# A change to a kernel

A Trainium2 kernel in raw Bass. Each change is traced through the code before it is run; then its result is given, and at the end why.

## The inputs

From the reference program:

~~~python
kernel_name = 'mk_xattn_ffn_d2_seqx_r8_266f6f'
~~~

The reference program's inputs, by name, type and shape:

~~~text
x: float32 [16, 56, 512]
ctx_4096: float32 [16, 1500, 512]
L0_xattn_conv_w: float32 [1, 2, 7]
L0_xattn_bn_gamma: float32 [1]
L0_xattn_bn_beta: float32 [1]
L0_ffn_router_w: float32 [512, 16]
L0_ffn_router_b: float32 [16]
L0_ffn_router_bias: float32 [16]
L0_ffn_ew1: float32 [16, 512, 128]
L0_ffn_eb1: float32 [16, 128]
L0_ffn_ew2: float32 [16, 512, 128]
L0_ffn_eb2: float32 [16, 128]
L0_ffn_ew3: float32 [16, 128, 512]
L0_ffn_eb3: float32 [16, 512]
L0_ffn_sw1: float32 [512, 256]
L0_ffn_sb1: float32 [256]
L0_ffn_sw2: float32 [512, 256]
L0_ffn_sb2: float32 [256]
L0_ffn_sw3: float32 [256, 512]
L0_ffn_sb3: float32 [512]
L1_xattn_Wq: float32 [512, 512]
L1_xattn_bq: float32 [512]
L1_xattn_Wk: float32 [512, 512]
L1_xattn_bk: float32 [512]
L1_ffn_W_base: float32 [512, 512]
L1_ffn_b_base: float32 [512]
L1_ffn_W_gate: float32 [8, 512]
L1_ffn_W_thr: float32 [512]
L1_ffn_b_thr: float32 [1]
L1_ffn_A_w: float32 [8, 16, 512]
L1_ffn_B_w: float32 [8, 512, 16]
~~~

## The kernel

This version passes the check below. Parts that the changes do not touch are left out, as marked.

~~~python
from contextlib import ExitStack
import concourse.bass as bass
from concourse import mybir
F32 = mybir.dt.float32
F32R = mybir.dt.float32r
I32 = mybir.dt.int32
BF16 = mybir.dt.bfloat16
ALU = mybir.AluOpType
ACT = mybir.ActivationFunctionType
AX = mybir.AxisListType
P = 128
BIG = 3.4028235e38
EPS = 1e-5
class Chain:
    def __init__(self, eng, sem, base=0):
        self.eng, self.sem, self.base, self.n = eng, sem, base, 0
    def step(self, ins):
        self.n += 1
        return ins.then_inc(self.sem, 1)
    def settle(self):
        self.eng.wait_ge(self.sem, self.base + self.n)
    def link(self, ins):
        self.step(ins)
        self.settle()
def bass_xattn_ffn_layers(nc, A, out):
    x_dram, ctx_dram = A["x"], A["ctx_4096"]
    B, C, D = x_dram.shape
    S = ctx_dram.shape[1]
    KD = D // P
    SP = 125
    SJ = S // SP
    SG = SJ // 4
    GW = 4 * SP
    R = 64
    T = B // 2
    TOK = B * R
    TOPK = 34
    NS = 40
    E, INTER = A["L0_ffn_ew1"].shape[0], A["L0_ffn_ew1"].shape[2]
    ES = E + 2
    GR = 4
    E1, RK = A["L1_ffn_A_w"].shape[0], A["L1_ffn_A_w"].shape[1]
    SCALE = float(D) ** -0.5
    ctx = ExitStack()
    with ctx:
        def sb(name, shape, dt=F32):
            return ctx.enter_context(nc.sbuf_tensor(name, shape, dt))
        def sem(name):
            return ctx.enter_context(nc.semaphore(name))
        PS = [ctx.enter_context(nc.psum_tensor(f"bank{i}", [P, 512], F32)) for i in range(3, 8)]
        PS3 = ctx.enter_context(nc.psum_tensor("banks012", [P, 3, 512], F32))
        bank = [PS3[:, 0, :], PS3[:, 1, :], PS3[:, 2, :]] + [t[:, :] for t in PS]
# ... lines 53 to 71 left out
        FT = work[:, 0:4 * 2 * GW].rearrange("p (s a n) -> p s a n", s=4, a=2)
# ... lines 73 to 134 left out
        STEPS = KD * SG
        with nc.sbuf_tensor("slots123", [P, 3 * SJ * D], F32) as slots123:
# ... lines 137 to 139 left out
        with ExitStack() as parts:
            def split_parts(name, width):
                return [parts.enter_context(nc.sbuf_tensor(f"{name}_{part}", [P, width], F32R)) for part in ("high", "low")]
# ... lines 143 to 151 left out
        h_parts = [a[:, :] for a in h2]
        names = """bf_ready searched rows_loaded sums_done partial_ready counts_done cmp_done dve_s pool_sel sel_ready flag_ready fb_tp_done fb_evac dve_fb dve_red pool_cr pool_over full_ready fsum_done fb_done wait_over act_over zeroed bias_loaded x_loaded const_loaded w_loaded ctx_loaded tp_done tp_evac ctxT_free
            ln_var ln_root ln_ready lnT_done lnT_evac pre_done pre_evac ph1 conv_in bn_a bn_b bn_c sig_in sig_out
            attT delta_ready delta_done delta_added router_done gates_ready gateT_done gateT_evac
            y0_done y_added wexp_loaded wexp_used h_done silu_done hT_ready y_done dve_ln dve_p1 dve_conv
# ... lines 157 to 164 left out
        def pairs_hw(t):
            return pair2[:, t * P:(t + 1) * P]
        block = ctx.enter_context(nc.Block())
        @block.sync
        def _(sp):
            sp.wait_ge(s["zeroed"], 1)
            for j in range(2):
                sp.dma_start(xnat[R * j:R * j + C, :, :],
# ... lines 173 to 177 left out
            def ctx_load(b, p):
                sp.dma_start(slot[p][0:SP], ctx_dram[b].rearrange("(j p) d -> p j d", p=SP)).then_inc(ctx_loaded[p], 16)
# ... lines 180 to 194 left out
            def load(dst, src):
                sp.dma_start(dst, src).then_inc(s["rows_loaded"], 16)
# ... lines 197 to 203 left out
            def expert_load(n, sl, e=None, h=None):
                if not (isinstance(n, int) and n < 2):
                    sp.wait_ge(s["w_split"], n - 1)
                if h is None:
                    w1, w2, w3d = A["L0_ffn_ew1"][e], A["L0_ffn_ew2"][e], A["L0_ffn_ew3"][e]
                else:
                    c = slice(h * INTER, (h + 1) * INTER)
                    w1, w2, w3d = A["L0_ffn_sw1"][:, c], A["L0_ffn_sw2"][:, c], A["L0_ffn_sw3"][c, :]
                sp.dma_start(w12[sl][:, 0], w1.rearrange("(k p) n -> p k n", p=P)).then_inc(wexp_loaded[sl], 16)
                sp.dma_start(w12[sl][:, 1], w2.rearrange("(k p) n -> p k n", p=P)).then_inc(wexp_loaded[sl], 16)
                sp.dma_start(w3[sl], w3d).then_inc(wexp_loaded[sl], 16)
            sp.wait_ge(s["pre_evac"], PRE_ACT)
            for m, v in enumerate((A["L0_ffn_sb3"], A["L1_ffn_b_base"])):
                sp.dma_start(bias_bc[:, m, :], v.rearrange("(a n) -> a n", a=1).broadcast_to([P, D])).then_inc(s["bias_loaded"], 16)
            for h in range(2):
                expert_load(h, h, h=h)
            with sp.Fori(0, E // 2) as i:
                for p in range(2):
                    expert_load(2 * i + p + 2, p, e=2 * i + p)
            sp.wait_ge(s["conv_in"], 1)
            def cslot_load(b, n, h):
                src = ctx_dram[b].rearrange("(j p) d -> p j d", p=SP)
                j = slice(h * SJ // 2, (h + 1) * SJ // 2)
                sp.dma_start(slot[n][0:SP, j], src[:, j]).then_inc(cslot_loaded[n], 16)
            for n in range(4):
                if n == 1:
                    sp.wait_ge(s["experts_done"], 1)
                for h in range(2):
                    cslot_load(n, n, h)
            with sp.Fori(0, T // 2 - 1) as i:
                for p in range(2):
                    for h in range(2):
                        sp.wait_ge(s[("o_half", "o_done")[h]], 2 * i + p + 1 + 2 * h)
                        for a in range(2):
                            cslot_load(4 * i + 2 * p + a + 4, 2 * p + a, h)
            for t in range(T):
                sp.wait_ge(s["fin_added"], t + 1)
                for j in range(2):
                    sp.dma_start(out[2 * t + j], xnat[R * j:R * j + C, t, :]).then_inc(s["stored"], 16)
            sp.wait_ge(s["stored"], 32 * T)
        @block.gpsimd
        def _(pool):
            pool.memset(xnat[:, :, :], 0.0).then_inc(s["zeroed"], 1)
            pool.memset(ones[:, :], 1.0).then_inc(s["zeroed"], 1)
            pool.memset(cpad[:, :, :], 0.0).then_inc(s["zeroed"], 1)
            pool.wait_ge(s["lnT_evac"], T)
            pool.memset(crucial, 0.0).then_inc(s["zeroed"], 1)
            pool.sem_inc(s["pool_sel"], 2)
            pool.wait_ge(s["zeroed"], 4)
            def split(b, p):
                pool.wait_ge(s["sel_ready"], b + 1)
                pool.sem_inc(s["pool_over"], 1)
                cols = bass.ds(b * R, C)
                pool.tensor_tensor(crucial[:, :, cols], sel[p][:, :, :], xnT[:, :, cols], ALU.mult).then_inc(s["pool_cr"], 1)
                pool.wait_ge(s["pool_cr"], b + 1)
                pool.sem_inc(s["pool_over"], 1)
                pool.tensor_tensor(xnT[:, :, cols], xnT[:, :, cols], crucial[:, :, cols], ALU.subtract).then_inc(s["pool_sel"], 1)
            with pool.Fori(0, T) as i:
                for p in range(2):
                    split(2 * i + p, p)
            def weights_low(n, p):
                pool.wait_ge(s["wh_done"], n + 1)
                pool.sem_inc(s["pool_over"], 1)
                pool.tensor_tensor(w2[p][1][:, :], wexp[p], w2[p][0][:, :].bitcast(F32), ALU.subtract).then_inc(s["w_split"], 1)
            weights_low(0, 0)
            weights_low(1, 1)
            pool.wait_ge(s["bias_loaded"], 32)
            for stage, which in ((2, 0), (4, 1)):
                pool.wait_ge(s["ln_ready"], stage * T)
                for t in range(T):
                    pool.tensor_tensor(xnat[:, t, :], xnat[:, t, :], bias_bc[:, which, :], ALU.add).then_inc(s["pool_bias"], 1)
                if which == 0:
                    with pool.Fori(0, E // 2) as i:
                        for p in range(2):
                            weights_low(2 * i + p + 2, p)
                    pool.wait_ge(s["q_evac"], 2 * KD)
                    pool.wait_ge(s["qbk_done"], 1)
                    with pool.Fori(0, T // 2) as i:
                        for p in range(2):
                            pool.wait_ge(s["o_done"], 2 * i + p + 1)
                            pool.tensor_copy(qring[:, p], qT[:, :, bass.ds((2 * i + p) * P, P)]).then_inc(s["q_ring"], 1)
        @block.scalar
        def _(act):
            def load(dst, src):
                act.dma_start(dst, src).then_inc(s["w_loaded"], 16)
            def row(a):
                return a.rearrange("(a n) -> a n", a=1)
            act.sem_inc(s["tp_evac"], 4)
            def ln_root(stage):
                act.wait_ge(s["ln_var"], stage + 1)
                act.activation(lns[:, :], lnv[:, :], ACT.Sqrt).then_inc(s["ln_root"], 1)
            def ln_evac(stage, parts=False):
                for t in range(T):
                    act.wait_ge(s["lnT_done"], stage * T + t + 1)
                    if parts:
                        act.activation(x_parts[0][:, :, t * P:(t + 1) * P],
                                       bank[4 + t % 4].rearrange("p (k n) -> p k n", k=KD), ACT.Copy).then_inc(s["xh_done"], 1)
                    act.activation(xnT[:, :, t * P:(t + 1) * P],
                                   bank[4 + t % 4].rearrange("p (k n) -> p k n", k=KD), ACT.Copy).then_inc(s["lnT_evac"], 1)
            def evac(b, p, g):
                act.wait_ge(s["tp_done"], b * KD * SG + g + 1)
                act.activation(ctxT[p][:, g // SG, (g % SG) * GW:(g % SG + 1) * GW],
                               bank[g % 4][:, 0:GW], ACT.Copy).then_inc(s["tp_evac"], 1)
            def search(b, p, last=False):
                for hp in range(8):
                    act.wait_ge(s["sums_done"], b * 8 + hp + 1)
                    act.activation(partial[hp % 2][0:SP, :], bank[4 + hp % 2][0:SP, 0:2 * P], ACT.Copy).then_inc(s["partial_ready"], 1)
                    if not last:
                        if hp == 0 and not (isinstance(b, int) and b == 0):
                            act.wait_ge(s["cmp_done"], b * 16)
                        for g in NEXT[hp]:
                            evac(b + 1, 1 - p, g)
            for g in range(KD * SG):
                evac(0, 0, g)
            ln_root(0)
            ln_evac(0)
            load(wq, A["L1_xattn_Wq"].rearrange("(k p) n -> p k n", p=P))
            load(wk, A["L1_xattn_Wk"].rearrange("(k p) n -> p k n", p=P))
            load(wb, A["L1_ffn_W_base"].rearrange("(k p) n -> p k n", p=P))
            load(aw, A["L1_ffn_A_w"].rearrange("e r d -> (e r) d"))
            for c in range(KD):
                load(bw[:, c, :].rearrange("p (e r) -> p e r", e=E1),
                     A["L1_ffn_B_w"][:, c * P:(c + 1) * P, :].rearrange("e p r -> p e r"))
            load(rw[:, :, :], A["L0_ffn_router_w"].rearrange("(k p) n -> p k n", p=P))
            load(eb3[:, :], A["L0_ffn_eb3"])
            load(rb_bc[:, 0, :], row(A["L0_ffn_router_b"]).broadcast_to([P, E]))
            load(rb_bc[:, 1, :], row(A["L0_ffn_router_bias"]).broadcast_to([P, E]))
            load(cw_bc[:, 0:14], A["L0_xattn_conv_w"].rearrange("a c k -> a (c k)").broadcast_to([P, 14]))
            load(cw_bc[:, 14:15], row(A["L0_xattn_bn_gamma"]).broadcast_to([P, 1]))
            load(cw_bc[:, 15:16], row(A["L0_xattn_bn_beta"]).broadcast_to([P, 1]))
            load(bthr_bc[:, :], row(A["L1_ffn_b_thr"]).broadcast_to([P, 1]))
            search(0, 0)
            with act.Fori(0, T - 1) as i:
                for p in range(2):
                    search(2 * i + 1 + p, 1 - p)
            search(B - 1, 1, last=True)
            act.wait_ge(s["flag_ready"], 1)
            with act.If(act.value_load(flag[0:1, 0:1], min_val=0, max_val=1) > 0):
                act.sem_inc(s["fb_evac"], 4)
                with act.Fori(0, T) as i:
                    for p in range(2):
                        act.wait_ge(s["ctxT_free"], 2 * i + p + 1)
                        for g in range(KD * SG):
                            act.wait_ge(s["fb_tp_done"], (2 * i + p) * KD * SG + g + 1)
                            act.activation(ctxT[p][:, g // SG, (g % SG) * GW:(g % SG + 1) * GW],
                                           bank[g % 4][:, 0:GW], ACT.Copy).then_inc(s["fb_evac"], 1)
            n = [0]
            def pre(dst, src):
                act.activation(dst, src, ACT.Copy).then_inc(s["pre_evac"], 1)
            def pre_wait():
                n[0] += 1
                act.wait_ge(s["pre_done"], n[0])
                return bank[4 + (n[0] - 1) % 4]
            b = pre_wait()
            pre(agT[:, :, 0:P], b.rearrange("p (k n) -> p k n", k=KD))
            b = pre_wait()
            pre(bT[:, :], b)
            act.wait_ge(s["searched"], 1)
            for k in range(KD):
                b = pre_wait()
                pre(wbT[:, k, :], b)
            b = pre_wait()
            pre(cols12[:, :], b[:, 0:12])
            pre(b12[:, 0, :], b[:, 16:16 + ES])
            pre(b12[:, 1, :], b[:, 48:48 + ES])
            pre(agT[:, :, P:P + E1], b[:, 80:80 + KD * E1].rearrange("p (k n) -> p k n", k=KD))
            pre(agT[:, :, P + E1], b[:, 0:4])
            for k in range(KD):
                b = pre_wait()
                pre(mq[:, k, :], b)
            act.wait_ge(s["bn_c"], 1)
            act.activation(sm[:, 4:5], sm[:, 3:4], ACT.Sqrt).then_inc(s["sig_out"], 1)
            act.wait_ge(s["sig_in"], 1)
            act.activation(zc[:, :], zc[:, :], ACT.Sigmoid).then_inc(s["sig_out"], 1)
            b = pre_wait()
            pre(uv[:, :, :], b[:, 0:8].rearrange("p (m k) -> p m k", m=2))
            pre(bqk[:, 5:6], b[:, 8:9])
            def weights_high(sl, turn):
                act.wait_ge(wexp_loaded[sl], turn * 48)
                act.activation(w2[sl][0][:, :], wexp[sl], ACT.Copy).then_inc(s["wh_done"], 1)
            weights_high(0, 1)
            weights_high(1, 1)
            ln_root(1)
            ln_evac(1, True)
            act.wait_ge(s["gates_ready"], 1)
            act.activation(lg2[:, :, :], lg[:, :, :], ACT.Exp).then_inc(s["logits_exp"], 1)
            def hidden(n, h, e):
                cols = slice(h * 512, (h + 1) * 512)
                act.wait_ge(s["h_done"], 2 * n + h + 1)
                act.sem_inc(s["act_over"], 1)
                act.activation(silu[h], bank[2 * h], ACT.Silu,
                               bias=b12[:, 0, e]).then_inc(s["silu_done"], 1)
                act.wait_ge(s["hT_ready"], 2 * n + h + 1)
                act.activation(h_parts[0][:, cols], hT[:, cols], ACT.Copy).then_inc(s["hh_done"], 1)
            def expert(n, e, e_next, sl, turn, more=True):
                hidden(n, 1, e)
                if more:
                    hidden(n + 1, 0, e_next)
                    act.wait_ge(s["y_done"], (n + 1) * T)
                    weights_high(sl, turn)
            def col(e):
                return bass.ds(e, 1)
            hidden(0, 0, slice(0, 1))
            expert(0, slice(0, 1), slice(1, 2), 0, 2)
            with act.Fori(0, E // 2 - 1) as i:
                for p in range(2):
                    n = 2 * i + p + 1
                    expert(n, col(n), col(n + 1), 1 - p, i + 2 + p)
            n = E - 1
            expert(n, slice(n, n + 1), slice(n + 1, n + 2), 1, E // 2 + 1)
            hidden(E, 1, slice(E, E + 1))
            hidden(E + 1, 0, slice(E + 1, E + 2))
            hidden(E + 1, 1, slice(E + 1, E + 2))
            ln_root(2)
            ln_evac(2)
            for y in range(2 * KD):
                act.wait_ge(s["q_done"], y + 1)
                act.activation(qT[:, y // 2, (y % 2) * 512:(y % 2 + 1) * 512], bank[4 + y % 4], ACT.Identity,
                               bias=uv[:, 1, y // 2:y // 2 + 1]).then_inc(s["q_evac"], 1)
            def f_evac(pair, e):
                act.wait_ge(s["ft_done"], pair * 2 * STEPS + 2 * e + 1)
                act.wait_ge(s["s_done"], pair * STEPS + e + 1)
                act.activation(FT[:, e % 4, 0, :], bank[3 + 2 * (e % 2)][:, 0:GW], ACT.Copy).then_inc(s["ft_act"], 1)
            def attention(pair, last=False):
                for e in range(4, STEPS):
                    f_evac(pair, e)
                if not last:
                    for e in range(2):
                        f_evac(pair + 1, e)
                act.wait_ge(s["neg_bias"], pair + 1)
                act.activation(probs.rearrange("p (g n) -> p g n", g=SG), PS3[:, :, 0:GW], ACT.Exp,
                               bias=am[:, 2:3], scale=SCALE, accum_out=am[:, 3:4]).then_inc(s["exp_done"], 1)
                if not last:
                    for e in range(2, 4):
                        f_evac(pair + 1, e)
                for g in range(SG):
                    act.wait_ge(s["pt_done"], pair * SG + g + 1)
                    act.activation(probsT[0:SP, 4 * g:4 * g + 4, :], bank[3 + g][0:SP, :].rearrange("p (j n) -> p j n", j=4),
                                   ACT.Copy).then_inc(s["pt_evac"], 1)
            for e in range(4):
                f_evac(0, e)
            with act.Fori(0, T - 1) as i:
                attention(i)
            attention(T - 1, last=True)
            ln_root(3)
            ln_evac(3)
            act.wait_ge(s["w_ready"], 1)
            act.activation(lg2[:, :, 0:9], lg[:, :, 0:9], ACT.Exp).then_inc(s["exp9"], 1)
            for t in range(2):
                act.wait_ge(s["hwT_done"], t + 1)
                act.activation(hT[:, t * 512:(t + 1) * 512], bank[2 + t], ACT.Copy).then_inc(s["hwT_evac"], 1)
        @block.tensor
        def _(pe):
            pe.sem_inc(s["o_done"], 2)
            pe.sem_inc(s["s_done"], 4)
            def mm(o, l, r, first, last):
                return pe.matmul(o, l, r, start=first, stop=last)
            def ln_turn(stage):
                for t in range(T):
                    pe.wait_ge(s["ln_ready"], stage * T + t + 1)
                    if t >= 4:
                        pe.wait_ge(s["lnT_evac"], stage * T + t - 3)
                    for k in range(KD):
                        ins = pe.transpose(bank[4 + t % 4][:, k * P:(k + 1) * P], normed[:, t, k * P:(k + 1) * P], ident[:, :])
                    ins.then_inc(s["lnT_done"], 1)
            pe.wait_ge(s["const_loaded"], 64)
            def turn_ctx(b, p, g):
                pe.wait_ge(s["tp_evac"], b * KD * SG + g + 1)
                for q in range(4):
                    ins = pe.transpose(bank[g % 4][:, q * SP:(q + 1) * SP],
                                       slot[p][0:SP, 4 * (g % SG) + q, (g // SG) * P:(g // SG + 1) * P], ident[0:SP, 0:SP])
                ins.then_inc(s["tp_done"], 1)
            def search(b, p, nxt=None, last=False):
                for hp in range(8):
                    h = hp % 2
                    ahead = [] if last else NEXT[hp]
                    for j in range(2):
                        if j == 1 and ahead:
                            if hp == 0:
                                pe.wait_ge(ctx_loaded[1 - p], nxt * 16)
                            turn_ctx(b + 1, 1 - p, ahead[0])
                        pe.wait_ge(s["cmp_done"], b * 16 + hp * 2 + j + 1)
                        for q in range(SJ):
                            ins = pe.matmul(bank[4 + h][0:SP, j * P:(j + 1) * P], above[2 * h + j][:, q * SP:(q + 1) * SP],
                                            identb[:, :], start=q == 0, stop=q == SJ - 1)
                    ins.then_inc(s["sums_done"], 1)
                    pe.wait_ge(s["partial_ready"], b * 8 + hp + 1)
                    for j in range(2):
                        ins = pe.matmul(bank[6 + h][:, j:j + 1], partial[h][0:SP, j * P:(j + 1) * P], onesb[0:SP, 0:1],
                                        start=True, stop=True)
                    ins.then_inc(s["counts_done"], 1)
                    for g in ahead[1:]:
                        turn_ctx(b + 1, 1 - p, g)
            pe.wait_ge(ctx_loaded[0], 16)
            for g in range(KD * SG):
                turn_ctx(0, 0, g)
            ln_turn(0)
            pe.wait_ge(s["bf_ready"], 2)
            search(0, 0, 1)
            with pe.Fori(0, T - 1) as i:
                for p in range(2):
                    search(2 * i + 1 + p, 1 - p, i + 2)
            search(B - 1, 1, last=True)
            pe.wait_ge(s["full_ready"], 1)
            mm(bank[4][0:1, 0:1], ones[:, 0:1], fsum[:, :], True, True).then_inc(s["fsum_done"], 1)
            pe.wait_ge(s["flag_ready"], 1)
            with pe.If(pe.value_load(flag[0:1, 0:1], min_val=0, max_val=1) > 0):
                with pe.Fori(0, T) as i:
                    for p in range(2):
                        pe.wait_ge(fb_loaded[p], (i + 1) * 16)
                        for g in range(KD * SG):
                            pe.wait_ge(s["fb_evac"], (2 * i + p) * KD * SG + g + 1)
                            for q in range(4):
                                ins = pe.transpose(bank[g % 4][:, q * SP:(q + 1) * SP],
                                                   slot[p][0:SP, 4 * (g % SG) + q, (g // SG) * P:(g // SG + 1) * P], ident[0:SP, 0:SP])
                            ins.then_inc(s["fb_tp_done"], 1)
            n = [0]
            freed = [0, 0, 0, 0]
            def job(evacs, build):
                if n[0] >= 4:
                    pe.wait_ge(s["pre_evac"], freed[n[0] % 4])
                build(bank[4 + n[0] % 4]).then_inc(s["pre_done"], 1)
                n[0] += 1
                job.total += evacs
                freed[(n[0] - 1) % 4] = job.total
            job.total = 0
            def j_rows(b):
                pe.transpose(b[:, 0:12], rows12, ident[0:12, 0:12])
                for m in range(2):
                    pe.transpose(b[:, 16 + 32 * m:16 + 32 * m + ES], b12rows[:, m, :], ident[0:ES, 0:ES])
                for k in range(KD):
                    ins = pe.transpose(b[:, 80 + k * E1:80 + (k + 1) * E1], gaterows[:, k * P:(k + 1) * P], ident[0:E1, 0:E1])
                return ins
            def j_aw(b):
                for k in range(KD):
                    ins = pe.transpose(b[:, k * P:(k + 1) * P], aw[:, k * P:(k + 1) * P], ident[:, :])
                return ins
            def j_bw(b):
                for c in range(KD):
                    ins = pe.transpose(b[:, c * P:(c + 1) * P], bw[:, c, :], ident[:, :])
                return ins
            def j_wb(k):
                def build(b):
                    for c in range(KD):
                        ins = pe.transpose(b[:, c * P:(c + 1) * P], wb[:, c, k * P:(k + 1) * P], ident[:, :])
                    return ins
                return build
            def j_mq(x):
                def build(b):
                    for k in range(KD):
                        ins = mm(b, wq[:, k, x * P:(x + 1) * P], wk[:, k, :], k == 0, k == KD - 1)
                    return ins
                return build
            def j_uv(b):
                for m, (w, at) in enumerate(((wq, 4), (wk, 8))):
                    for x in range(KD):
                        for k in range(KD):
                            mm(b[:, 4 * m + x:4 * m + x + 1], w[:, k, x * P:(x + 1) * P], cols12[:, at + k:at + k + 1],
                               k == 0, k == KD - 1)
                pe.wait_ge(s["pre_cc"], 1)
                return mm(b[:, 8:9], ones[:, :], bqk[:, 4:5], True, True)
            pe.wait_ge(s["w_loaded"], W_LOADS * 16)
            job(1, j_aw)
            job(1, j_bw)
            for k in range(KD):
                job(1, j_wb(k))
            pe.wait_ge(s["rows_loaded"], ROW_LOADS * 16)
            job(5, j_rows)
            for k in range(KD):
                job(1, j_mq(k))
            pe.wait_ge(s["pre_evac"], PRE_ACT - 2)
            pe.wait_ge(s["conv_in"], 1)
            for ch in range(2):
                ins = pe.transpose(bank[4][:, ch * P:(ch + 1) * P], st[:, ch].rearrange("p k a b -> p (k a b)"), ident[:, :])
            ins.then_inc(s["bn_a"], 1)
            pe.wait_ge(s["bn_b"], 1)
            mm(bank[5][:, 0:1], pathmean[:, :], sm[:, 0:1], True, True).then_inc(s["bn_a"], 1)
            pe.wait_ge(s["bn_b"], 2)
            mm(bank[5][:, 1:2], pathmean[:, :], sm[:, 2:3], True, True).then_inc(s["bn_a"], 1)
            pe.wait_ge(s["sig_out"], 2)
            pe.transpose(bank[6][:, 0:P], zc[:, :], ident[:, :]).then_inc(s["attT"], 1)
            job(2, j_uv)
            assert job.total == PRE_ACT
            pe.wait_ge(s["delta_ready"], 1)
            for t in range(T):
                if t >= 4:
                    pe.wait_ge(s["delta_added"], t - 3)
                for k in range(KD):
                    ins = pe.transpose(bank[t % 4][:, k * P:(k + 1) * P], xnT[:, k, t * P:(t + 1) * P], ident[:, :])
                ins.then_inc(s["delta_done"], 1)
            ln_turn(1)
            pe.wait_ge(s["lnT_evac"], 2 * T)
            for t in range(T):
                for k in range(KD):
                    ins = mm(bank[0][:, t * E:(t + 1) * E], xnT[:, k, t * P:(t + 1) * P], rw[:, k, :], k == 0, k == KD - 1)
            ins.then_inc(s["router_done"], 1)
            PASSES = ((0, 0), (0, 1), (1, 0))
            def hidden(n, h, sl):
                if h == 0:
                    pe.wait_ge(s["w_split"], n + 1)
                if not (isinstance(n, int) and n == 0):
                    pe.wait_ge(s["hT_ready"], 2 * n - 2 + h + 1)
                for m in range(2):
                    for k in range(KD):
                        for a, b in PASSES:
                            ins = mm(bank[2 * h + m], w12_parts[sl][a][:, m, k, :], x_parts[b][:, k, h * 512:(h + 1) * 512],
                                     k == 0 and a + b == 0, k == KD - 1 and a == 1)
                ins.then_inc(s["h_done"], 1)
            def outputs(n, h, sl):
                pe.wait_ge(s["h_split"], 2 * n + h + 1)
                for t in range(4 * h, 4 * h + 4):
                    if not (isinstance(n, int) and n == 0 and t < 4):
                        pe.wait_ge(s["y_added"], n * T + t - 3)
                    for a, b in PASSES:
                        ins = mm(bank[4 + t % 4], h_parts[a][:, t * P:(t + 1) * P], w3_parts[sl][b], a + b == 0, a == 1)
                    ins.then_inc(s["y_done"], 1)
            def expert(n, sl):
                hidden(n, 1, sl)
                outputs(n, 0, sl)
                hidden(n + 1, 0, 1 - sl)
                outputs(n, 1, sl)
# ... lines 625 to 645 left out
            ln_turn(2)
            pe.wait_ge(s["lnT_evac"], 3 * T)
            for y in range(2 * KD):
                if y >= 4:
# ... lines 650 to 659 left out
            pe.wait_ge(s["q_evac"], 2 * KD)
            def turn(pair, p, e):
                g, k = e // KD, e % KD
                for a in range(2):
                    pe.wait_ge(s[("ft_act", "ft_dve")[a]], pair * STEPS + e + 1)
                    for q in range(4):
                        ins = pe.transpose(bank[3 + 2 * (e % 2) + a][:, q * SP:(q + 1) * SP],
                                           slot[2 * p + a][0:SP, 4 * g + q, k * P:(k + 1) * P], ident[0:SP, 0:SP])
                    ins.then_inc(s["ft_done"], 1)
            def score(pair, p, e):
                g, k = e // KD, e % KD
                pe.wait_ge(s["ft_act"], pair * STEPS + e + 3)
                pe.wait_ge(s["ft_dve"], pair * STEPS + e + 3)
                for a in range(2):
                    rows = slice(R * a, R * a + R)
                    ins = mm(bank[g][rows, 0:GW], qring[:, p, k, rows], FT[:, e % 4, a, :], k == 0, k == KD - 1)
                ins.then_inc(s["s_done"], 1)
            def attention(pair, p, loads):
                pe.wait_ge(s["q_ring"], pair + 1)
                for e in range(STEPS):
                    score(pair, p, e)
                    if e + 4 < STEPS:
                        turn(pair, p, e + 4)
                if loads is not None:
                    for a in range(2):
                        pe.wait_ge(cslot_loaded[2 * (1 - p) + a], loads * 32)
                    for e in range(4):
                        turn(pair + 1, 1 - p, e)
                    pe.wait_ge(s["ft_act"], (pair + 1) * STEPS + 6)
                    pe.wait_ge(s["ft_dve"], (pair + 1) * STEPS + 6)
                pe.wait_ge(s["exp_done"], pair + 1)
                for g in range(SG):
                    for q in range(4):
                        ins = pe.transpose(bank[3 + g][0:SP, q * P:(q + 1) * P], probs[:, (4 * g + q) * SP:(4 * g + q + 1) * SP], ident[:, :])
                    ins.then_inc(s["pt_done"], 1)
                pe.wait_ge(s["o_added"], pair + 1)
                for j in range(SJ):
                    if j % 4 == 0:
                        pe.wait_ge(s["pt_evac"], pair * SG + j // 4 + 1)
                    for a in range(2):
                        rows = slice(R * a, R * a + R)
                        ins = mm(bank[7][rows, :], probsT[0:SP, j, rows], slot[2 * p + a][0:SP, j, :], j == 0, j == SJ - 1)
                    if j == SJ // 2 - 1:
                        ins.then_inc(s["o_half"], 1)
                ins.then_inc(s["o_done"], 1)
            pe.sem_inc(s["ft_act"], 2)
            pe.sem_inc(s["ft_dve"], 2)
            pe.sem_inc(s["o_added"], 1)
            for a in range(2):
                pe.wait_ge(cslot_loaded[a], 32)
            for e in range(4):
                turn(0, 0, e)
            with pe.Fori(0, T // 2 - 1) as i:
                for p in range(2):
                    attention(2 * i + p, p, i + 1 + p)
            attention(T - 2, 0, T // 2)
            attention(T - 1, 1, None)
            ln_turn(3)
            pe.wait_ge(s["lnT_evac"], 4 * T)
            for t in range(T):
                for k in range(KD):
                    ins = mm(bank[0][:, t * 9:(t + 1) * 9], xnT[:, k, t * P:(t + 1) * P], agT[:, k, P:P + 9], k == 0, k == KD - 1)
            ins.then_inc(s["gl_done"], 1)
            for t in range(T):
                for k in range(KD):
                    ins = mm(bank[2 + t // 4][:, (t % 4) * P:(t % 4 + 1) * P], xnT[:, k, t * P:(t + 1) * P], agT[:, k, 0:P], k == 0, k == KD - 1)
                if t % 4 == 3:
                    ins.then_inc(s["h9_done"], 1)
            def base(t):
                if t >= 4:
                    pe.wait_ge(s["fin_added"], t - 3)
                for k in range(KD):
                    mm(bank[4 + t % 4], xnT[:, k, t * P:(t + 1) * P], wbT[:, k, :], k == 0, False)
            def low_rank(t):
                mm(bank[4 + t % 4], hT[:, t * P:(t + 1) * P], bT[:, :], False, True).then_inc(s["fin_done"], 1)
            for t in range(4):
                base(t)
            for t in range(T):
                if t % 4 == 0:
                    pe.wait_ge(s["hw_ready"], t // 4 + 1)
                ins = pe.transpose(bank[2 + t // 4][:, (t % 4) * P:(t % 4 + 1) * P], pairs_hw(t), ident[:, :])
                if t % 4 == 3:
                    ins.then_inc(s["hwT_done"], 1)
            pe.wait_ge(s["hwT_evac"], 1)
            for t in range(4):
                low_rank(t)
            pe.wait_ge(s["hwT_evac"], 2)
            for t in range(4, T):
                base(t)
                low_rank(t)
        @block.vector
        def _(dve):
            ln = Chain(dve, s["dve_ln"])
            def layernorm(stage):
                for t in range(T):
                    ln.step(dve.bn_stats(bnst[:, t, :], xnat[:, t, :]))
                ln.settle()
                for t in range(T):
                    ln.step(dve.bn_aggr(bnmv[:, t, :], bnst[:, t, :]))
                ln.settle()
                dve.tensor_scalar(lnv[:, :], bnmv[:, :, 1], EPS, None, ALU.add).then_inc(s["ln_var"], 1)
                dve.wait_ge(s["ln_root"], stage + 1)
                ln.link(dve.reciprocal(lnr[:, :], lns[:, :]))
                for t in range(T):
                    dve.tensor_scalar(normed[:, t, :], xnat[:, t, :], bnmv[:, t, 0:1], lnr[:, t:t + 1],
                                      ALU.subtract, ALU.mult).then_inc(s["ln_ready"], 1)
            dve.sem_inc(s["ctxT_free"], 2)
            dve.wait_ge(s["zeroed"], 2)
            dve.wait_ge(s["x_loaded"], 32)
            layernorm(0)
            dve.wait_ge(s["lnT_evac"], T)
            dve.wait_ge(s["zeroed"], 4)
            dve.wait_ge(s["const_loaded"], 64)
            ini = Chain(dve, s["pre_dve"])
            dve.tensor_copy(identb[:, :], ident[:, :]).then_inc(s["bf_ready"], 1)
            dve.memset(onesb[:, :], 1.0).then_inc(s["bf_ready"], 1)
            ini.link(dve.memset(full[:, :], 0.0))
            def bc(ap, n):
                return ap.unsqueeze(2).broadcast_to([P, KD, n])
            def over_wait():
                dve.sem_inc(s["wait_over"], 1)
            def sort_1(ch, b, p):
                if ch.n:
                    ch.settle()
                dve.wait_ge(s["tp_evac"], (b + 1) * KD * SG + 4)
                ch.step(dve.tensor_copy(cands[p], ctxT[p][:, :, 0:C]))
                ch.step(dve.memset(thr_ns[p][:, 0, :], BIG))
                ch.step(dve.memset(thr_ns[p][:, 1, :], float(TOPK)))
            def sort_2(ch, p):
                ch.settle()
                over_wait()
                for k in range(KD):
                    ch.step(dve.max(sorted15[p][:, k, 0:8], cands[p][:, k, :]))
            def sort_3(ch, p):
                ch.settle()
                over_wait()
                for k in range(KD):
                    ch.step(dve.match_replace(out=spare56[:, k, :], in_to_replace=sorted15[p][:, k, 0:8], in_values=cands[p][:, k, :],
                                              imm_value=-BIG))
            def sort_4(ch, p):
                ch.settle()
                over_wait()
                for k in range(KD):
                    ch.step(dve.max(sorted15[p][:, k, 8:16], spare56[:, k, :]))
                ch.settle()
            def compare(p, n, h):
                w = 7 >> n
                for k in (2 * h, 2 * h + 1):
                    dve.tensor_scalar(above[k], ctxT[p][:, k, :], sorted15[p][:, k, w:w + 1], None, ALU.is_gt).then_inc(s["cmp_done"], 1)
            def picks(ch, b, p):
                thr = bc(thr_ns[p][:, 0, :], C)
                flat = lambda t: t[:, :, :].rearrange("p k c -> p (k c)")
                def one():
                    ch.step(dve.tensor_tensor(fnew, sorted15[p][:, :, 14], thr_ns[p][:, 0, :], ALU.is_ge))
                    ch.step(dve.tensor_scalar(s1[:, :], thr_ns[p][:, 1, :], -1.0, float(TOPK), ALU.mult, ALU.add))
                    ch.step(dve.tensor_tensor(f1[:, :, :], cands[p], thr, ALU.is_equal))
                def two():
                    ch.settle()
                    ch.step(dve.tensor_tensor(full[:, :], full[:, :], fnew, ALU.add))
                    ch.step(dve.tensor_tensor_scan(flat(f2), reset[:, :], flat(f1), 0.0, ALU.mult, ALU.add))
                def three():
                    ch.settle()
                    ch.step(dve.tensor_tensor(f2[:, :, :], f2[:, :, :], f1[:, :, :], ALU.mult))
                def four():
                    ch.settle()
                    ch.step(dve.tensor_tensor(f1[:, :, :], cands[p], thr, ALU.is_ge))
                    ch.step(dve.tensor_tensor(f2[:, :, :], f2[:, :, :], bc(s1[:, :], C), ALU.is_le))
                def five():
                    ch.settle()
                    dve.wait_ge(s["pool_sel"], b + 1)
                    dve.tensor_tensor(sel[p][:, :, :], f1[:, :, :], f2[:, :, :], ALU.mult).then_inc(s["sel_ready"], 1)
                return [one, two, three, four, five]
            def search(b, p, first=False, last=False):
                ch = Chain(dve, s["dve_s"], SORT_STEPS if first else SORT_STEPS - PICK_STEPS + b * SEARCH_STEPS)
                pieces = [] if first else picks(ch, b - 1, 1 - p)
                def step(n, h):
                    w = 7 >> n
                    ks = slice(2 * h, 2 * h + 2)
                    counts = bank[6 + h][:, 0:2]
                    dve.wait_ge(s["counts_done"], b * 8 + 2 * n + h + 1)
                    ch.link(dve.tensor_scalar(okay[:, ks], counts, TOPK - 0.5, None, ALU.is_lt))
                    over_wait()
                    ch.step(dve.copy_predicated(thr_ns[p][:, 0, ks], okay[:, ks], sorted15[p][:, ks, w]))
                    ch.step(dve.copy_predicated(thr_ns[p][:, 1, ks], okay[:, ks], counts))
                    if n < 3:
                        ch.step(dve.copy_predicated(sorted15[p][:, ks, 0:w], okay[:, ks].unsqueeze(2).broadcast_to([P, 2, w]),
                                                    sorted15[p][:, ks, w + 1:2 * w + 1]))
                    ch.settle()
                for n in range(3):
                    for h in range(2):
                        step(n, h)
                        compare(p, n + 1, h)
                        if pieces:
                            pieces.pop(0)()
                        if not last:
                            if (n, h) == (1, 1):
                                sort_1(ch, b + 1, 1 - p)
                            if (n, h) == (2, 0):
                                sort_2(ch, 1 - p)
                            if (n, h) == (2, 1):
                                sort_3(ch, 1 - p)
                step(3, 0)
                if not last:
                    sort_4(ch, 1 - p)
                    compare(1 - p, 0, 0)
                step(3, 1)
                if not last:
                    compare(1 - p, 0, 1)
                assert ch.n == SEARCH_STEPS - (SORT_STEPS if last else 0) - (PICK_STEPS if first else 0), ch.n
            ch0 = Chain(dve, s["dve_s"])
            sort_1(ch0, 0, 0)
            for sort in (sort_2, sort_3, sort_4):
                sort(ch0, 0)
            for h in range(2):
                compare(0, 0, h)
            search(0, 0, first=True)
            with dve.Fori(0, T - 1) as i:
                for p in range(2):
                    search(2 * i + 1 + p, 1 - p)
            search(B - 1, 1, last=True)
            end = Chain(dve, s["dve_s"], SORT_STEPS - PICK_STEPS + B * SEARCH_STEPS - SORT_STEPS)
            for piece in picks(end, B - 1, 1):
# ... lines 882 to 975 left out
            def gates_of(k, path):
                return attA[:, (2 * k + path) * B:(2 * k + path + 1) * B].unsqueeze(2).broadcast_to([P, B, R])
# ... lines 978 to 992 left out
            for t in range(T):
                cols = slice(t * P, (t + 1) * P)
                dve.wait_ge(s["lnT_evac"], T + t + 1)
                dve.tensor_tensor(x_parts[1][:, :, cols], xnT[:, :, cols], x_parts[0][:, :, cols].bitcast(F32),
                                  ALU.subtract).then_inc(s["x_split"], 1)
# ... lines 998 to 1000 left out
            def over(ap, n):
                return ap.unsqueeze(2).broadcast_to([P, ap.shape[1], n])
            def per_tile(ap):
                return ap.unsqueeze(1).broadcast_to([P, T, ap.shape[1]])
# ... lines 1005 to 1014 left out
            def ranks(v, n, low, res):
                q, q2 = (pair_tables[:, a, 0:T * n * n].rearrange("p (t a b) -> p t a b", t=T, a=n) for a in range(2))
                mine = v.unsqueeze(3).broadcast_to([P, T, n, n])
                other = v.unsqueeze(2).broadcast_to([P, T, n, n])
                rt.step(dve.tensor_tensor(q, other, mine, ALU.is_gt))
                rt.link(dve.tensor_tensor(q2, other, mine, ALU.is_equal))
                rt.link(dve.tensor_tensor(q2, q2, low.unsqueeze(1).broadcast_to([P, T, n, n]), ALU.mult))
                rt.link(dve.tensor_tensor(q, q, q2, ALU.add))
                rt.link(dve.tensor_reduce(res, q, AX.X, ALU.add))
# ... lines 1024 to 1046 left out
            def hidden(n, h, e):
                cols = slice(h * 512, (h + 1) * 512)
                dve.wait_ge(s["silu_done"], 2 * n + h + 1)
                dve.scalar_tensor_tensor(out=hT[:, cols], in0=bank[2 * h + 1], scalar=b12[:, 1, e],
                                         in1=silu[h], op0=ALU.add, op1=ALU.mult).then_inc(s["hT_ready"], 1)
                dve.wait_ge(s["hh_done"], 2 * n + h + 1)
                dve.tensor_tensor(h_parts[1][:, cols], hT[:, cols], h_parts[0][:, cols].bitcast(F32), ALU.subtract).then_inc(s["h_split"], 1)
            def outputs(n, h, e):
                for t in range(4 * h, 4 * h + 4):
                    dve.wait_ge(s["y_done"], n * T + t + 1)
                    if t == 0 and not (isinstance(n, int) and n == 0):
                        dve.wait_ge(s["y_added"], n * T)
                    dve.scalar_tensor_tensor(out=xnat[:, t, :], in0=bank[4 + t % 4], scalar=gate[:, t, e],
                                             in1=xnat[:, t, :], op0=ALU.mult, op1=ALU.add).then_inc(s["y_added"], 1)
            def expert(n, e, e_next):
                hidden(n, 1, e)
                outputs(n, 0, e)
                hidden(n + 1, 0, e_next)
                outputs(n, 1, e)
            def col(e):
                return bass.ds(e, 1)
# ... lines 1068 to 1089 left out
            def f_evac(pair, e):
                dve.wait_ge(s["ft_done"], pair * 2 * STEPS + 2 * e + 2)
                dve.wait_ge(s["s_done"], pair * STEPS + e + 1)
                dve.tensor_copy(FT[:, e % 4, 1, :], bank[4 + 2 * (e % 2)][:, 0:GW]).then_inc(s["ft_dve"], 1)
            def attention(pair, last=False):
                at = Chain(dve, s["dve_at"], pair * 6)
                def group_max(g):
                    dve.wait_ge(s["s_done"], pair * STEPS + KD * (g + 1) + 4)
                    at.step(dve.tensor_reduce(gmax[:, g:g + 1], bank[g][:, 0:GW], AX.X, ALU.max))
# ... lines 1099 to 1158 left out
PRE_ACT = 5 + 1 + 1 + 4 + 4 + 2
SORT_STEPS = 3 + 12
PICK_STEPS = 3 + 2 + 1 + 2
SEARCH_STEPS = SORT_STEPS + PICK_STEPS + 2 * (4 * 3 + 3)
FALLBACK_STEPS = 1 + 20 + 16 + 3 + PICK_STEPS + 1 + 2
NEXT = [[0, 1, 2], [3, 4, 5], [6, 7, 8], [9, 10, 11], [], [], [], []]
W_LOADS = 4 + 4 + 1 + 1 + 2 + 3 + 1
ROW_LOADS = 3 + 1 + 4
_INS = ['x', 'ctx_4096', 'L0_xattn_conv_w', 'L0_xattn_bn_gamma', 'L0_xattn_bn_beta', 'L0_ffn_router_w', 'L0_ffn_router_b',
# ... lines 1168 to 1171 left out
def _constants():
# ... lines 1173 to 1180 left out
    return {"ident": np.eye(128, dtype=np.float32),
            "pathmean": (path[:, None] == path[None, :]).astype(np.float32) / 64,
            "lower": np.tile(np.concatenate(low), (128, 1)),
            "reset": np.tile(reset.reshape(-1), (128, 1))}
def kernel(**inputs):
# ... lines 1186 to 1193 left out
    for name, v in given.items():
        a = _np.ascontiguousarray(v)
        arrays[f"in_{name}_dram"] = a
        A[name] = nc.dram_tensor(f"in_{name}_dram", a.shape, _mybir.dt.from_np(a.dtype), kind="ExternalInput").ap()
    out = nc.dram_tensor("out_0_dram", (16, 56, 512), _mybir.dt.float32, kind="ExternalOutput").ap()
# ... lines 1199 to 1202 left out
~~~

## The check

Each version is built for the chip and then run in the instruction-level simulator with its race detector on. The run must end, and the outputs must be finite and agree with the reference within bounds. A version can fail by a data race, a semaphore race, a deadlock, NaN or inf, wrong values, a read of memory that it has not written, or a refusal by the build. The simulator fills memory that was never written with NaN and refuses most reads of bytes that still belong to an earlier tile. The race detector takes semaphore waits and drains, with what follows from them, as order. Queue order serves between TensorE's matmuls and transposes, except in the row-tile case below; on another engine it does not order a compute instruction's write after an earlier compute instruction's read, whatever the distance. It also counts as data races, when nothing orders them, two engines on one PSUM bank and 32-partition quadrant, reads included; two matmuls from different row tiles of one tiling mode into one bank and quadrant; and two Pool instructions in which different Q7 cores both read or both write the same 16 partitions, the cores being counted from each operand's start partition. A wait on an engine's compute instruction covers its earlier compute instructions. Most reads of SBUF or PSUM bytes last written under another tensor's name are refused, padding included.

## Change 1, to the kernel above

~~~diff
--- before.py
+++ after.py
@@ -313,9 +313,9 @@
                             act.wait_ge(s["cmp_done"], b * 16)
                         for g in NEXT[hp]:
                             evac(b + 1, 1 - p, g)
+            ln_root(0)
             for g in range(KD * SG):
                 evac(0, 0, g)
-            ln_root(0)
             ln_evac(0)
             load(wq, A["L1_xattn_Wq"].rearrange("(k p) n -> p k n", p=P))
             load(wk, A["L1_xattn_Wk"].rearrange("(k p) n -> p k n", p=P))
@@ -767,8 +767,6 @@
             dve.wait_ge(s["zeroed"], 2)
             dve.wait_ge(s["x_loaded"], 32)
             layernorm(0)
-            dve.wait_ge(s["lnT_evac"], T)
-            dve.wait_ge(s["zeroed"], 4)
             dve.wait_ge(s["const_loaded"], 64)
             ini = Chain(dve, s["pre_dve"])
             dve.tensor_copy(identb[:, :], ident[:, :]).then_inc(s["bf_ready"], 1)
~~~

### Trace

1. The diff, hunk by hunk.
   - ACT: `ln_root(0)` moves ahead of the twelve `evac(0, 0, g)`. It touches `ln_var`, `ln_root`, `lnv`, `lns`.
   - DVE: `dve.wait_ge(s["lnT_evac"], T)` after `layernorm(0)` is removed. It touches `lnT_evac` and whatever it ordered after ACT's `ln_evac(0)`, which reads banks 4 to 7 and writes `xnT`.
   - DVE: `dve.wait_ge(s["zeroed"], 4)` is removed. It touches `zeroed` and Pool's `memset(crucial, 0.0)`.

2. Sizes. `SG` is 3 (`probs` viewed as `"p (g n) -> p g n"` with `g=SG` takes the three banks of `PS3`, and `NEXT` lists 12 turns), D = 512, so KD = 4 and KD*SG = 12. B = 16, so T = 8.

3. Hunk one: can ACT's early wait close a cycle? `ln_root(0)` waits for `ln_var` >= 1. DVE raises it after `zeroed` >= 2, `x_loaded` >= 32 and its own `ln` chain. The x loads on SP wait only for `zeroed` >= 1, and Pool's first three memsets wait for nothing. None of these need an evacuation. Meanwhile PE turns g = 0..3 on the four primed counts (`act.sem_inc(s["tp_evac"], 4)`) and stalls at g = 4 until ACT resumes. DVE then needs `ln_root` >= 1, which ACT gives earlier than before. No cycle.

4. Does the move disturb `lns`? The Sqrt increments `ln_root` on completion, and DVE's reciprocal waits for it. `lns` has the same single writer and reader in this stage. Closed by `dve.wait_ge(s["ln_root"], stage + 1)`.

5. Hunk three, `zeroed` >= 4. Pool's fourth memset still waits for `lnT_evac` >= 8, and Pool itself waits for `zeroed` >= 4 before its first `split`. So Pool's writes of `crucial` remain ordered after the memset. Whether `crucial`, `cands`, `above` or `spare56` share bytes with `normed` is in left-out lines; nothing is concluded from that.

6. Hunk two: which later DVE waits still imply `lnT_evac` >= 8? After `layernorm(0)` come `const_loaded` >= 64, the two `bf_ready` increments, and `sort_1(ch0, 0, 0)` with `tp_evac` >= (0+1)*12 + 4 = 16. The primed 4 plus the twelve evacuations of block 0 make 16, and ACT issues those before `ln_evac(0)`. `sort_2` to `sort_4` wait only on `dve_s`. Then `compare(0, 0, h)` increments `cmp_done` to 1..4. So `cmp_done` = 1 no longer implies any `lnT_evac` count.

7. Who relied on that? PE's `ln_turn(0)` writes `bank[4 + t % 4]`: t = 0..3 to banks 4..7, t = 4 to bank 4 again after `lnT_evac` >= 1, and t = 7 to bank 7 after `lnT_evac` >= 4. On leaving, PE knows only that evacuations t = 0..3 are finished. ACT's read of bank 4 for t = 4, whose increment makes `lnT_evac` 5, may be outstanding.

8. PE's next accesses. `pe.wait_ge(s["bf_ready"], 2)` is met by DVE right after `const_loaded`. In `search(0, 0, 1)`, hp = 0, j = 0 has no `turn_ctx` before it; it waits for `cmp_done` >= 1 and starts matmuls into `bank[4 + h][0:SP, 0:128]`, which is bank 4. Could another wait order this after ACT's t = 4 read? `bf_ready` and `cmp_done` come from DVE, whose only knowledge of ACT is `ln_root` 1 and `tp_evac` 16, both before `ln_evac(0)`. PE's own knowledge stops at `lnT_evac` 4. There is no such wait.

9. The two accesses are ACT `activation(xnT[:, :, 512:640], bank[4]...)`, reading bank 4 on 128 partitions, and PE matmuls writing bank 4 on partitions 0 to 124. The Trainium skill's PSUM page says that two engines on one bank and quadrant at once collide, and that the hardware does not arbitrate. The write could also overwrite the transposes before ACT copies them. DVE's sorting may delay the matmul in practice, but duration is not order.

10. Remaining banks. The counts into bank 6 wait for `partial_ready` >= 1, which ACT issues after `ln_evac(0)`, so t = 6 is covered; bank 5 (hp = 1) and bank 7 follow the same wait. `turn_ctx(1, 1, 0)` at j = 1 uses bank 0, whose block-0 copies are covered by `tp_evac` >= 13 and the later counts. Middle and last search trips inherit order through `partial_ready`. Only bank 4 at hp = 0 is open.

11. Forecast. The ACT move is harmless, no increment was added, and no wait became ambiguous. The removed `lnT_evac` wait was, in the printed lines, the only path ordering the first search matmul into bank 4 after ACT's evacuation of tile 4. The missing order exists on every schedule, so a data race in PSUM should be reported first. Aliasing in unseen lines could only add to it.

Verdict before the run: it fails with a data race (chance of passing: 4 in 100).

### Result

The version failed with a data race.

~~~text
PsumBankConflict: PSUM bank conflict (core 0): PE WRITE(bank4) and the earlier Activation READ(bank4) both use PSUM bank 1, partitions 0-31, and nothing orders them: the earlier instruction is Activation instruction #18 and engine PE is only synchronized with Activation instructions through #17.
Prior Instruction I-459 : ACT Activation wait:S[lnT_done]>=5 out=[dt.float32@xnT_set+512:[[4096, 128], [1024, 4], [1, 128]]] in=[dt.float32@bank4_set:[[512, 128], [1, 512]], 0, 1, 0] func=ActivationFunctionType.Copy  update:S[lnT_evac]++1
Current Instruction I-1391 :  PE Matmult wait:S[cmp_done]>=1 out=[dt.float32@bank4_set:[[512, 125], [1, 128]]] in=[dt.bfloat16@identb_set:[[128, 128], [1, 128]], dt.bfloat16@mq_set:[[4096, 128], [1, 125]]] start_tensor_calc=True stop_tensor_calc=False tile_size=(128, 128) tile_position=(0, 0) 
~~~

## Trying a fix

Step 8 found this. PE's I-1391 needs only `cmp_done` >= 1, while I-459, released by `lnT_done` >= 5, is Activation #18; PE knows #17. PE itself must wait for all T `lnT_evac` counts before searching, leaving DVE's removed waits out.

~~~diff
--- before.py
+++ after.py
@@ -499,4 +499,5 @@
                 turn_ctx(0, 0, g)
             ln_turn(0)
+            pe.wait_ge(s["lnT_evac"], T)
             pe.wait_ge(s["bf_ready"], 2)
             search(0, 0, 1)
~~~

The new wait orders every search matmul after ACT's eight evacuations. Their transposes precede it on PE, so it closes no cycle, and later `lnT_evac` increments come from the same ACT queue. DVE may still sort earlier. The remaining risk is aliasing in left-out lines between `normed` or `crucial` and the sort's tables, formerly covered by the two removed waits; the first sort ran before I-1391 without a report, which makes that less likely. Chance of passing: 86 in 100.

The patched version passed the check.

The pass confirms that PE's own wait cures the fault; the patched version was not run on a chip. For bank 4 a count of 5 would do, so the count of T = 8 also gives up overlap of the first search matmuls with ACT's copies of tiles 5 to 7. DVE may still sort early. Byte sharing in left-out lines, which the forecast weighs, stays unproven, and no run tested a hunk alone.

## Why change 1 failed

The rule that decides the case is the check's: two engines on one PSUM bank and 32-partition quadrant need an order between them. Before the change DVE supplied it twice, through `dve.wait_ge(s["lnT_evac"], T)` and through `dve.wait_ge(s["zeroed"], 4)`, because Pool's fourth memset follows `pool.wait_ge(s["lnT_evac"], T)`. DVE's later signals passed it on to PE. A chip is exposed to the fault too, as step 9 says.

The trace in hindsight. Step 11 is false where it calls the removed `lnT_evac` wait the only path that ordered this pair: the removed `zeroed` >= 4 was a second one, through Pool's own wait for `lnT_evac` >= 8. Step 5 looked at that wait only for `crucial` and shared bytes. The forecast stands because the change removes both. Steps 7 and 8 decided it, and they hold. Step 10's closures also recount: `tp_evac` >= 13 less the primed 4 covers nine evacuations, through g = 8, the last earlier use of bank 0 in that block.

Step 5 left possible byte sharing open because the allocations are not printed. The patched version lacks both DVE waits and passes, so the simulator finds no fault there from removing `zeroed` >= 4 or from moving `ln_root(0)`. It settles nothing about a chip.

To carry over. When a wait is removed on one engine, list the other engines that took its order from that engine's later signals. Here, compare the last evacuation that PE is ordered after, by its own waits or through another engine's signals, with the bank's last reader before PE writes it again.
